# A change to a kernel

A Trainium2 kernel in Tile. Each change is traced through the code before it is run; then its result is given, and at the end why.

## The inputs

From the reference program:

~~~python
kernel_name = 'mk_adj_preln_d1_adj_512_d36d89'
def setup_inputs(seed: int = 0):
    np.random.seed(seed)
    _w = jnp.asarray
    def _rec_inputs():
        import jax
        import jax.numpy as jnp
        _gk = jax.random.key(seed)
        x = -0.0002928 + 1 * jax.random.normal(jax.random.fold_in(_gk, 1), (16, 1024, 512), jnp.float32)
        _w = (1.0 + jnp.arange(1024, dtype=jnp.float32)) ** -0.5
        _w = _w / _w.mean()
        _pij = jnp.clip(0.00390625 * _w[:, None] * _w[None, :], 0.0, 1.0)
        _a = jax.random.uniform(jax.random.fold_in(_gk, 2), (1024, 1024)) < _pij
        _a = jnp.logical_or(_a, jnp.eye(1024, dtype=bool))
        _af = _a.astype(jnp.float32)
        adj = _af
        return x, adj
    x, adj = _rec_inputs()
    def _L0_gnn_setup():
        import jax, jax.numpy as jnp
        import numpy as np
        B, N, D = (4, 2048, 512)
        H, HD = (8, 64)
        key = jax.random.key(seed)
        ks = jax.random.split(key, 6)
        x = jax.random.normal(ks[0], (B, N, D), dtype=jnp.float32)
        adj = (jax.random.uniform(ks[1], (N, N)) < 0.1).astype(jnp.float32)
        adj = jnp.maximum(adj, jnp.eye(N, dtype=jnp.float32))
        s = 0.02
        Wq = jax.random.normal(ks[2], (D, H * HD), dtype=jnp.float32) * s
        Wk = jax.random.normal(ks[3], (D, H * HD), dtype=jnp.float32) * s
        Wv = jax.random.normal(ks[4], (D, H * HD), dtype=jnp.float32) * s
        bq = jnp.zeros((H * HD,), dtype=jnp.float32)
        bk = jnp.zeros((H * HD,), dtype=jnp.float32)
        bv = jnp.zeros((H * HD,), dtype=jnp.float32)
        return {'x': x, 'adj': adj, 'Wq': Wq, 'bq': bq, 'Wk': Wk, 'bk': bk, 'Wv': Wv, 'bv': bv}
    _L0_gnn_all = _L0_gnn_setup()
    _L0_gnn_in = {k: v for k, v in _L0_gnn_all.items() if k in ('Wq', 'bq', 'Wk', 'bk', 'Wv', 'bv', )}
    del _L0_gnn_all
    return {
        "x": x,
        "adj": adj,
        "L0_gnn_Wq": _L0_gnn_in["Wq"],
        "L0_gnn_bq": _L0_gnn_in["bq"],
        "L0_gnn_Wk": _L0_gnn_in["Wk"],
        "L0_gnn_bk": _L0_gnn_in["bk"],
        "L0_gnn_Wv": _L0_gnn_in["Wv"],
        "L0_gnn_bv": _L0_gnn_in["bv"],
    }
~~~

## The kernel

This version passes the check below.

~~~python
from contextlib import ExitStack
import concourse.bass as bass
import concourse.tile as tile
from concourse import mybir
from concourse.bass import ts
from concourse.masks import make_identity
from concourse._compat import with_exitstack
F32 = mybir.dt.float32
I32 = mybir.dt.int32
AF = mybir.ActivationFunctionType
ALU = mybir.AluOpType
AX = mybir.AxisListType
P = 128
H = 8
HD = 64
EPS = 1e-5
BIG = 1e9
SUM_MAX = 2.0**40
SUM_MIN = 2.0**-30
CAPS = (11, 8, 6, 5, 4, 4, 3, 2)
PIECE = 5
PIECES = 17
LIST = CAPS[0] + PIECE * PIECES
UNITS = ((7, 0, 2), (6, 0, 3), (5, 0, 4), (4, 0, 4), (3, 0, 5), (2, 0, 6), (1, 0, 4), (1, 4, 4), (0, 0, 6), (-1, 0, 5), (0, 6, 5))
UMAX = max(n for _, _, n in UNITS)
SLOTS = sum(n for _, _, n in UNITS)
def main_path(tc, x, adj, Wq, bq, Wk, bk, Wv, bv, out, sums, cover):
    nc = tc.nc
    B, N, D = x.shape
    NT = N // P
    DC = D // P
    NU = len(UNITS)
    x_rows = x.rearrange("b n d -> (b n) d")
    out_rows = out.rearrange("b n d -> (b n) d")
    on = bass.IndirectOffsetOnAxis
    with ExitStack() as ctx:
        pool = lambda name, bufs=1, **k: ctx.enter_context(tc.tile_pool(name=name, bufs=bufs, **k))
        const = pool("const")
        xpool = pool("xpool", 14)
        hpool = pool("hpool", 2)
        htpool = pool("htpool", 12)
        kvpool = pool("kvpool", 3)
        gpool = pool("gpool", 3)
        work = pool("work", 2)
        small = pool("small", 4)
        wpool = pool("wpool", 3)
        dram = pool("dram", 3, space=bass.MemoryType.DRAM)
        psum = bass.MemoryType.PSUM
        ps_h = pool("ps_h", 1, space=psum)
        ps_kv = pool("ps_kv", 2, space=psum)
        ps_q = pool("ps_q", 2, space=psum)
        ps_a = pool("ps_a", 2, space=psum)
        ps_n = pool("ps_n", 1, space=psum)
        def adj_tile(name):
            return gpool.tile([P, 4, N], F32, tag="g", name=name)
        adj_a = [adj_tile(f"adj_{g}") for g in range(NT // 4)]
        for t in range(NT):
            nc.sync.dma_start(adj_a[t // 4][:, t % 4, :], adj[ts(t, P), :])
        ident = const.tile([P, P], F32, tag="ident", name="ident")
        make_identity(nc, ident)
        minus_half = const.tile([P, 1], F32, tag="mhalf", name="minus_half")
        nc.gpsimd.memset(minus_half, -0.5)
        rows = gpool.tile([P, 5, N], F32, tag="g", name="rows")
        iota, key_row, rank_row, from_end, junk = (rows[:, k, :] for k in range(5))
        nc.gpsimd.iota(iota, pattern=[[1, N]], base=0, channel_multiplier=0, allow_small_or_imprecise_dtypes=True)
        place = const.tile([P, NT], F32, tag="place", name="place")
        nc.gpsimd.iota(place, pattern=[[P, NT]], base=0, channel_multiplier=1, allow_small_or_imprecise_dtypes=True)
        below = const.tile([P, P], F32, tag="below", name="below")
        nc.vector.tensor_scalar(below, iota[:, :P], place[:, 0:1], None, op0=ALU.is_gt)
        W = {}
        bias = {}
        for name, w, vec in (("k", Wk, bk), ("v", Wv, bv), ("q", Wq, bq)):
            W[name] = const.tile([P, DC, H * HD], F32, tag="w" + name, name="w" + name)
            nc.sync.dma_start(W[name], w.rearrange("(c p) n -> p c n", p=P))
            bias[name] = const.tile([P, H * HD], F32, tag="b" + name, name=f"b{name}_rows")
            nc.sync.dma_start(bias[name], bass.AP(tensor=vec.tensor, offset=vec.offset, ap=[[0, P], [1, H * HD]]))
        degree = const.tile([P, NT], F32, tag="degree", name="degree")
        key = const.tile([P, NT], F32, tag="key", name="key")
        rank = const.tile([P, NT], F32, tag="rank", name="rank")
        perm_f = const.tile([P, NT], F32, tag="perm_f", name="perm_f")
        perm = const.tile([P, NT], I32, tag="perm", name="perm")
        for t in range(NT):
            nc.vector.tensor_scalar(
                junk, adj_a[t // 4][:, t % 4, :], 0.0, None, op0=ALU.not_equal, op1=ALU.add, accum_out=degree[:, t : t + 1]
            )
        nc.vector.scalar_tensor_tensor(key, degree, float(N), place, op0=ALU.mult, op1=ALU.subtract)
        def as_row(row, col, name):
            for half in range(2):
                pt = ps_q.tile([P, 4, P], F32, tag="q", name=f"p_{name}_{half}")
                for j in range(4):
                    t = 4 * half + j
                    nc.tensor.transpose(pt[:, j, :], col[:, t : t + 1].to_broadcast([P, P]), ident)
                nc.scalar.copy(row[:, ts(half, 512)], pt.rearrange("p j q -> p (j q)"))
        as_row(key_row, key, "key_row")
        for t in range(NT):
            nc.vector.tensor_scalar(
                junk, key_row, key[:, t : t + 1], None, op0=ALU.is_gt, op1=ALU.add, accum_out=rank[:, t : t + 1]
            )
        as_row(rank_row, rank, "rank_row")
        for t in range(NT):
            nc.vector.scalar_tensor_tensor(
                junk, rank_row, place[:, t : t + 1], iota, op0=ALU.is_equal, op1=ALU.mult, accum_out=perm_f[:, t : t + 1]
            )
            nc.vector.tensor_copy(perm[:, t : t + 1], perm_f[:, t : t + 1])
        X, HN, HT, KV, ST = {}, {}, {}, {}, {}
        def tile_at(n):
            return n // NT, NT - 1 - n % NT
        def nth(b, t):
            return b * NT + NT - 1 - t
        def load_x(n):
            b, t = tile_at(n)
            X[n] = xpool.tile([P, D], F32, tag="x", name=f"x_{b}_{t}")
            nc.gpsimd.indirect_dma_start(
                out=X[n][:], out_offset=None, in_=x_rows, in_offset=on(ap=perm[:, t : t + 1], axis=0), element_offset=b * N * D
            )
        def stats(n):
            b, t = tile_at(n)
            st = small.tile([P, nc.vector.BN_STATS_DIM], F32, tag="st", name=f"st_{b}_{t}")
            mv = small.tile([P, nc.vector.BN_AGGR_DIM], F32, tag="mv", name=f"mv_{b}_{t}")
            rstd = small.tile([P, 1], F32, tag="rstd", name=f"rstd_{b}_{t}")
            nc.vector.bn_stats(st, X[n])
            nc.vector.bn_aggr(mv, st)
            nc.vector.tensor_scalar_add(rstd, mv[:, 1:2], EPS)
            nc.gpsimd.tensor_tensor(rstd, rstd, minus_half, ALU.pow)
            ST[n] = mv, rstd
        def norm(n):
            b, t = tile_at(n)
            mv, rstd = ST.pop(n)
            shift = small.tile([P, 1], F32, tag="shift", name=f"shift_{b}_{t}")
            nc.vector.scalar_tensor_tensor(shift, mv[:, 0:1], -1.0, rstd, op0=ALU.mult, op1=ALU.mult)
            HN[n] = hpool.tile([P, D], F32, tag="h", name=f"h_{b}_{t}")
            nc.scalar.activation(HN[n], X[n], AF.Relu, bias=shift, scale=rstd)
        def flip(n):
            b, t = tile_at(n)
            hn = HN.pop(n)
            pt = ps_h.tile([P, DC, P], F32, tag="pht", name=f"pht_{b}_{t}")
            for c in range(DC):
                nc.tensor.transpose(pt[:, c, :], hn[:, ts(c, P)], ident)
            HT[n] = htpool.tile([P, DC, P], F32, tag="hT", name=f"hT_{b}_{t}")
            nc.scalar.copy(HT[n], pt)
        def project(pt, name, n):
            for c in range(DC):
                nc.tensor.matmul(pt, HT[n][:, c, :], W[name][:, c, :], start=(c == 0), stop=(c == DC - 1))
        def proj_kv(n):
            b, t = tile_at(n)
            if b not in KV:
                KV[b] = dram.tile([N, 2 * D], F32, tag="kv", name=f"kv_{b}")
            kv = kvpool.tile([P, 2, D], F32, tag="kvt", name=f"kvt_{b}_{t}")
            for j, name in enumerate("kv"):
                pt = ps_kv.tile([P, D], F32, tag="pkv", name=f"p{name}_{b}_{t}")
                project(pt, name, n)
                nc.vector.tensor_tensor(kv[:, j, :], pt, bias[name], ALU.add)
            nc.sync.dma_start(KV[b][ts(t, P), :], kv.rearrange("p j d -> p (j d)"))
        spot = const.tile([P, SLOTS], F32, tag="spot", name="spot")
        index = const.tile([P, SLOTS], I32, tag="index", name="index")
        mask = const.tile([P, SLOTS], F32, tag="mask", name="mask")
        first_col = {}
        col = 0
        for tile_, first, count in UNITS:
            first_col[tile_, first] = col
            col += count
        owner = const.tile([P, P], F32, tag="owner", name="owner")
        owner_t = const.tile([P, P], F32, tag="owner_t", name="owner_t")
        def spread(t, found):
            for tile_, first, count in UNITS:
                if tile_ == t:
                    c = first_col[t, first]
                    nc.vector.tensor_copy(spot[:, c : c + count], found[:, first : first + count])
        def make_lists():
            nc.vector.tensor_scalar(from_end, rank_row, -1.0, float(N), op0=ALU.mult, op1=ALU.add)
            adj_p = [adj_tile(f"adj_sorted_{g}") for g in range(NT // 4)]
            for t in range(NT):
                row = adj_p[t // 4][:, t % 4, :]
                nc.gpsimd.indirect_dma_start(out=row, out_offset=None, in_=adj, in_offset=on(ap=perm[:, t : t + 1], axis=0))
                nc.vector.scalar_tensor_tensor(row, row, 0.0, from_end, op0=ALU.not_equal, op1=ALU.mult)
                if t:
                    found = small.tile([P, 8], F32, tag="found", name=f"found_{t}")
                    nc.vector.max(found, row)
                    spread(t, found)
            row = adj_p[0][:, 0, :]
            found = const.tile([P, LIST + 1], F32, tag="found0", name="found_0")
            for k in range(LIST // 8):
                nc.vector.max(found[:, ts(k, 8)], row)
                if k < LIST // 8 - 1:
                    nc.vector.match_replace(row, found[:, ts(k, 8)], row, 0.0)
            spread(0, found)
            rest = found[:, CAPS[0] : LIST]
            flag = small.tile([P, PIECES], F32, tag="flag", name="flag")
            count = small.tile([P, 1], F32, tag="count", name="count")
            nc.vector.tensor_scalar(
                flag, rest.rearrange("p (c k) -> p c k", k=PIECE)[:, :, 0], 0.0, None, op0=ALU.is_gt, op1=ALU.add, accum_out=count
            )
            before = ps_n.tile([P, 1], F32, tag="n", name="p_before")
            nc.tensor.matmul(before, below, count, start=True, stop=True)
            begin = found[:, LIST : LIST + 1]
            nc.vector.tensor_copy(begin, before)
            end = small.tile([P, 1], F32, tag="end", name="end")
            nc.vector.tensor_tensor(end, begin, count, ALU.add)
            nc.vector.tensor_scalar(owner, iota[:, :P], end, None, op0=ALU.is_lt)
            nc.vector.scalar_tensor_tensor(owner, iota[:, :P], begin, owner, op0=ALU.is_ge, op1=ALU.mult)
            p_ot = ps_h.tile([P, P], F32, tag="pht", name="p_owner_t")
            nc.tensor.transpose(p_ot, owner, ident)
            nc.scalar.copy(owner_t, p_ot)
            width = LIST + 1 - CAPS[0]
            p_list = ps_n.tile([P, width], F32, tag="n", name="p_list")
            nc.tensor.matmul(p_list, owner, found[:, CAPS[0] : LIST + 1], start=True, stop=True)
            part = small.tile([P, 1], F32, tag="part", name="part")
            nc.vector.tensor_tensor(part, place[:, 0:1], p_list[:, width - 1 : width], ALU.subtract)
            pick = small.tile([P, PIECES], F32, tag="pick", name="pick")
            nc.vector.tensor_scalar(pick, iota[:, :PIECES], part, None, op0=ALU.is_equal)
            picked = small.tile([P, PIECES, PIECE], F32, tag="picked", name="picked")
            nc.vector.tensor_tensor(
                picked,
                p_list[:, : PIECES * PIECE].rearrange("p (c k) -> p c k", k=PIECE),
                pick[:, :, None].to_broadcast([P, PIECES, PIECE]),
                ALU.mult,
            )
            c = first_col[-1, 0]
            nc.vector.tensor_reduce(spot[:, c : c + PIECE], picked.rearrange("p c k -> p k c"), AX.X, ALU.add)
            at = small.tile([P, SLOTS], F32, tag="at", name="at")
            nc.vector.tensor_scalar(at, spot, -1.0, float(N), op0=ALU.mult, op1=ALU.add)
            nc.vector.tensor_scalar(index, at, float(N - 1), None, op0=ALU.min)
            nc.vector.tensor_scalar(mask, spot, 0.0, -BIG * HD**0.5, op0=ALU.is_equal, op1=ALU.mult)
            used = small.tile([P, SLOTS], F32, tag="used", name="used")
            nc.vector.tensor_scalar(used, spot, 0.0, None, op0=ALU.is_gt, op1=ALU.add, accum_out=cover[:, 0:1])
            nc.vector.tensor_reduce(cover[:, 1:2], degree, AX.X, ALU.add)
        Q, G, WT, ACC = {}, {}, {}, {}
        def queries(b, t):
            pt = ps_q.tile([P, D], F32, tag="q", name=f"pq_{b}_{t}")
            if t >= 0:
                project(pt, "q", nth(b, t))
                HT.pop(nth(b, t))
            else:
                nc.tensor.matmul(pt, owner, Q[b, 0], start=True, stop=True)
                Q[b, t] = pt
                return
            if t == 0:
                q = Q[b, t] = work.tile([P, D], F32, tag="q0", name=f"q0_{b}")
            else:
                q = Q[b, t] = pt
            nc.vector.tensor_tensor(q, pt, bias["q"], ALU.add)
        def gather(i):
            b, u = divmod(i, NU)
            t, first, count = UNITS[u]
            c = first_col[t, first]
            G[i] = gpool.tile([P, UMAX, 2, D], F32, tag="g", name=f"g_{b}_{u}")
            for s in range(count):
                nc.gpsimd.indirect_dma_start(
                    out=G[i][:, s].rearrange("p j d -> p (j d)"),
                    out_offset=None,
                    in_=KV[b][:],
                    in_offset=on(ap=index[:, c + s : c + s + 1], axis=0),
                )
        def score(i):
            b, u = divmod(i, NU)
            t, first, count = UNITS[u]
            c = first_col[t, first]
            k = G[i][:, :count, 0, :]
            nc.vector.tensor_tensor(k, k, Q[b, t][:, None, :].to_broadcast([P, count, D]), ALU.mult)
            if first == 0:
                WT[b, t] = wpool.tile([P, CAPS[t] if t >= 0 else PIECE, H], F32, tag="w" if t else "w0", name=f"w_{b}_{t}")
            w = WT[b, t][:, first : first + count, :]
            nc.vector.tensor_reduce(w, k.rearrange("p s (h d) -> p s h d", h=H), AX.X, ALU.add)
            nc.vector.tensor_tensor(w, w, mask[:, c : c + count, None].to_broadcast([P, count, H]), ALU.add)
            nc.scalar.activation(w, w, AF.Exp, scale=HD**-0.5)
        ON_ACT = ()
        def weigh(i):
            b, u = divmod(i, NU)
            t, first, count = UNITS[u]
            v = G[i][:, :count, 1, :].rearrange("p s (h d) -> p s h d", h=H)
            w = WT[b, t][:, first : first + count, :]
            if u in ON_ACT:
                for s in range(count):
                    for h in range(H):
                        nc.scalar.mul(v[:, s, h, :], v[:, s, h, :], w[:, s, h : h + 1])
            else:
                nc.vector.tensor_tensor(v, v, w[:, :, :, None].to_broadcast([P, count, H, HD]), ALU.mult)
        BY_REDUCE = (9,)
        def add_up(i):
            b, u = divmod(i, NU)
            t, first, count = UNITS[u]
            v = G.pop(i)[:, :count, 1, :]
            home = max(t, 0)
            units = [k for k, (t_, _, _) in enumerate(UNITS) if max(t_, 0) == home]
            if u == units[0]:
                ACC[b, home] = ps_a.tile([P, D], F32, tag="acc", name=f"acc_{b}_{home}")
            acc = ACC[b, home]
            if u in BY_REDUCE:
                r = work.tile([P, D], F32, tag="r", name=f"r_{b}_{u}")
                nc.vector.tensor_reduce(r, v.rearrange("p s d -> p d s"), AX.X, ALU.add)
                terms = [r]
            else:
                terms = [v[:, s, :] for s in range(count)]
            for k, term in enumerate(terms):
                nc.tensor.matmul(
                    acc,
                    owner_t if t < 0 else ident,
                    term,
                    start=(u == units[0] and k == 0),
                    stop=(u == units[-1] and k == len(terms) - 1),
                )
        def finish(b, t):
            s = sums[:, b * NT + t, :]
            nc.vector.tensor_reduce(s, WT.pop((b, t)).rearrange("p s h -> p h s"), AX.X, ALU.add)
            if t == 0:
                more = small.tile([P, H], F32, tag="more", name=f"more_{b}")
                nc.vector.tensor_reduce(more, WT.pop((b, -1)).rearrange("p s h -> p h s"), AX.X, ALU.add)
                pt = ps_n.tile([P, H], F32, tag="n", name=f"p_more_{b}")
                nc.tensor.matmul(pt, owner_t, more, start=True, stop=True)
                nc.vector.tensor_tensor(s, s, pt, ALU.add)
            nc.vector.tensor_scalar(s, s, 2.0**-60, None, op0=ALU.max)
            inv = small.tile([P, H], F32, tag="inv", name=f"inv_{b}_{t}")
            nc.vector.reciprocal(inv, s)
            o = work.tile([P, D], F32, tag="o", name=f"o_{b}_{t}")
            nc.vector.tensor_mul(
                o.rearrange("p (h d) -> p h d", h=H),
                ACC.pop((b, t)).rearrange("p (h d) -> p h d", h=H),
                inv[:, :, None].to_broadcast([P, H, HD]),
            )
            nc.gpsimd.tensor_tensor(o, o, X.pop(nth(b, t)), ALU.add)
            nc.gpsimd.indirect_dma_start(
                out=out_rows, out_offset=on(ap=perm[:, t : t + 1], axis=0), in_=o[:], in_offset=None, element_offset=b * N * D
            )
        tiles = B * NT
        done = [0]
        def ahead(n):
            if n + 3 < tiles:
                load_x(n + 3)
            if n + 2 < tiles:
                stats(n + 2)
            if n + 1 < tiles:
                flip(n + 1)
            proj_kv(n)
            if n + 2 < tiles:
                norm(n + 2)
        def go_ahead(target):
            while done[0] < min(tiles, target):
                ahead(done[0])
                done[0] += 1
        for n in range(min(3, tiles)):
            load_x(n)
        for n in range(min(2, tiles)):
            stats(n)
            norm(n)
        flip(0)
        make_lists()
        LEAD = 2
        with tc.manual_schedule(engines={mybir.EngineType.PE, mybir.EngineType.DVE, mybir.EngineType.Activation, mybir.EngineType.Pool}):
            go_ahead(NT + LEAD)
            total = B * NU
            gather(0)
            gather(1)
            queries(0, UNITS[0][0])
            passed = 0
            for i in range(total):
                b, u = divmod(i, NU)
                if u == 0:
                    passed = 0
                passed += UNITS[u][2]
                score(i)
                if i:
                    weigh(i - 1)
                go_ahead(NT * (b + 1) + LEAD + NT * passed // SLOTS)
                if i + 1 < total:
                    nb, nu = divmod(i + 1, NU)
                    nt = UNITS[nu][0]
                    if (nb, nt) not in Q:
                        queries(nb, nt)
                if i:
                    add_up(i - 1)
                if i + 2 < total:
                    gather(i + 2)
                if i:
                    pb, pu = divmod(i - 1, NU)
                    home = max(UNITS[pu][0], 0)
                    if pu == NU - 1 or max(UNITS[pu + 1][0], 0) != home:
                        finish(pb, home)
            weigh(total - 1)
            add_up(total - 1)
            finish(B - 1, 0)
def general_path(tc, x, adj, Wq, bq, Wk, bk, Wv, bv, out):
    nc = tc.nc
    B, N, D = x.shape
    NT, NH, DC = N // P, N // 512, D // P
    TH = NT // NH
    with ExitStack() as ctx:
        pool = lambda name, bufs=1, **k: ctx.enter_context(tc.tile_pool(name=name, bufs=bufs, **k))
        const = pool("g_const")
        one = pool("g_one")
        work = pool("g_work", 2)
        ps = pool("g_ps", 2, space=bass.MemoryType.PSUM)
        ident = const.tile([P, P], F32, tag="ident", name="g_ident")
        make_identity(nc, ident)
        minus_half = const.tile([P, 1], F32, tag="mhalf", name="g_minus_half")
        nc.gpsimd.memset(minus_half, -0.5)
        W, bias = {}, {}
        for name, w, vec in (("k", Wk, bk), ("q", Wq, bq), ("v", Wv, bv)):
            W[name] = const.tile([P, DC, H * HD], F32, tag="w" + name, name="g_w" + name)
            nc.sync.dma_start(W[name], w.rearrange("(c p) n -> p c n", p=P))
            if name == "v":
                bias[name] = const.tile([P, H * HD], F32, tag="bv", name="g_bv_rows")
                src = bass.AP(tensor=vec.tensor, offset=vec.offset, ap=[[0, P], [1, H * HD]])
            else:
                bias[name] = const.tile([P, DC], F32, tag="b" + name, name=f"g_b{name}_cols")
                src = vec.rearrange("(c p) -> p c", p=P)
            nc.sync.dma_start(bias[name], src)
        mask = const.tile([P, NT, N], F32, tag="mask", name="g_mask")
        for t in range(NT):
            nc.sync.dma_start(mask[:, t, :], adj[ts(t, P), :])
            nc.vector.tensor_scalar(mask[:, t, :], mask[:, t, :], 0.0, BIG, op0=ALU.is_equal, op1=ALU.mult)
        with tc.For_i(0, B, 1) as b:
            X = one.tile([P, NT, D], F32, tag="x", name="g_x")
            nc.sync.dma_start(X, x[bass.ds(b, 1), :, :].rearrange("o (t p) d -> p (o t) d", p=P))
            HT = one.tile([P, DC, N], F32, tag="hT", name="g_hT")
            for t in range(NT):
                st = work.tile([P, nc.vector.BN_STATS_DIM], F32, tag="st", name=f"g_st_{t}")
                mv = work.tile([P, nc.vector.BN_AGGR_DIM], F32, tag="mv", name=f"g_mv_{t}")
                rstd = work.tile([P, 1], F32, tag="rstd", name=f"g_rstd_{t}")
                nc.vector.bn_stats(st, X[:, t, :])
                nc.vector.bn_aggr(mv, st)
                nc.vector.tensor_scalar_add(rstd, mv[:, 1:2], EPS)
                nc.gpsimd.tensor_tensor(rstd, rstd, minus_half, ALU.pow)
                hn = work.tile([P, D], F32, tag="hn", name=f"g_hn_{t}")
                nc.vector.tensor_scalar(hn, X[:, t, :], mv[:, 0:1], rstd, op0=ALU.subtract, op1=ALU.mult)
                pt = ps.tile([P, DC, P], F32, tag="a", name=f"g_pht_{t}")
                for c in range(DC):
                    nc.tensor.transpose(pt[:, c, :], hn[:, ts(c, P)], ident)
                nc.scalar.activation(HT[:, :, ts(t, P)], pt, AF.Relu)
            QT = one.tile([P, DC, N], F32, tag="qT", name="g_qT")
            KT = one.tile([P, DC, N], F32, tag="kT", name="g_kT")
            V = one.tile([P, NT, H * HD], F32, tag="v", name="g_v")
            for name, dst in (("q", QT), ("k", KT)):
                for p in range(DC):
                    for hf in range(NH):
                        acc = ps.tile([P, 512], F32, tag="a", name=f"g_p{name}_{p}_{hf}")
                        for c in range(DC):
                            nc.tensor.matmul(acc, W[name][:, c, ts(p, P)], HT[:, c, ts(hf, 512)], start=(c == 0), stop=(c == DC - 1))
                        d, bcol = dst[:, p, ts(hf, 512)], bias[name][:, p : p + 1]
                        if name == "q":
                            nc.vector.tensor_scalar(d, acc, bcol, -(HD**-0.5), op0=ALU.add, op1=ALU.mult)
                        else:
                            nc.scalar.activation(d, acc, AF.Identity, bias=bcol)
            for t in range(NT):
                acc = ps.tile([P, 512], F32, tag="a", name=f"g_pv_{t}")
                for c in range(DC):
                    nc.tensor.matmul(acc, HT[:, c, ts(t, P)], W["v"][:, c, :], start=(c == 0), stop=(c == DC - 1))
                nc.vector.tensor_add(V[:, t, :], acc, bias["v"])
            for it in range(NT):
                inv = work.tile([P, H], F32, tag="sum", name=f"g_sum_{it}")
                o = work.tile([P, D], F32, tag="o", name=f"g_o_{it}")
                for h in range(H):
                    p, rows = h // 2, slice((h % 2) * HD, (h % 2) * HD + HD)
                    sc = ps.tile([P, NH, 512], F32, tag="s", name=f"g_s_{it}_{h}", bufs=1)
                    for hf in range(NH):
                        nc.tensor.matmul(sc[:, hf, :], QT[rows, p, ts(it, P)], KT[rows, p, ts(hf, 512)], start=True, stop=True)
                    s = work.tile([P, N], F32, tag="S", name=f"g_S_{it}_{h}")
                    nmax = work.tile([P, 1], F32, tag="nmax", name=f"g_nmax_{it}_{h}")
                    nc.vector.tensor_tensor_reduce(
                        s, sc.rearrange("p a b -> p (a b)"), mask[:, it, :], 1.0, 3.0e38, ALU.add, ALU.min, nmax
                    )
                    nc.scalar.activation(s, s, AF.Exp, bias=nmax, scale=-1.0, accum_out=inv[:, h : h + 1])
                    pt = work.tile([P, NT, P], F32, tag="PT", name=f"g_PT_{it}_{h}")
                    for g in range(NT // 4):
                        pp = ps.tile([P, 4, P], F32, tag="a", name=f"g_pt_{it}_{h}_{g}")
                        for j in range(4):
                            nc.tensor.transpose(pp[:, j, :], s[:, ts(4 * g + j, P)], ident)
                        nc.vector.tensor_copy(pt[:, 4 * g : 4 * g + 4, :], pp)
                    po = ps.tile([P, HD], F32, tag="o", name=f"g_po_{it}_{h}")
                    for t in range(NT):
                        nc.tensor.matmul(po, pt[:, t, :], V[:, t, ts(h, HD)], start=(t == 0), stop=(t == NT - 1))
                    nc.vector.tensor_copy(o[:, ts(h, HD)], po)
                nc.vector.reciprocal(inv, inv)
                nc.vector.tensor_mul(
                    o.rearrange("p (h d) -> p h d", h=H),
                    o.rearrange("p (h d) -> p h d", h=H),
                    inv[:, :, None].to_broadcast([P, H, HD]),
                )
                nc.vector.tensor_add(o, o, X[:, it, :])
                nc.sync.dma_start(out[bass.ds(b, 1), ts(it, P), :].rearrange("o p d -> p (o d)"), o)
def all_rows_fine(tc, pool, sums, cover, count):
    nc = tc.nc
    flat = sums.rearrange("p i s -> p (i s)")
    both = pool.tile([P, 4], F32, tag="c_both", name="c_both")
    nc.vector.tensor_reduce(both[:, 0:1], flat, AX.X, ALU.add)
    nc.vector.tensor_reduce(both[:, 1:2], flat, AX.X, ALU.min)
    nc.vector.tensor_scalar(both[:, 0:1], both[:, 0:1], SUM_MAX, None, op0=ALU.is_lt)
    nc.vector.tensor_scalar(both[:, 1:2], both[:, 1:2], SUM_MIN, None, op0=ALU.is_gt)
    nc.vector.tensor_copy(both[:, 2:4], cover)
    ones = pool.tile([P, 1], F32, tag="c_ones", name="c_ones")
    nc.gpsimd.memset(ones, 1.0)
    with tc.tile_pool(name="c_ps", bufs=1, space=bass.MemoryType.PSUM) as ps:
        n = ps.tile([1, 4], F32, tag="n", name="c_n")
        nc.tensor.matmul(n, ones, both, start=True, stop=True)
        got = pool.tile([1, 4], F32, tag="c_got", name="c_got")
        nc.vector.tensor_copy(got, n)
        nc.vector.tensor_tensor(got[:, 2:3], got[:, 2:3], got[:, 3:4], ALU.subtract)
        total = pool.tile([1, 1], F32, tag="c_total", name="c_total")
        nc.vector.tensor_reduce(total, got[:, 0:3], AX.X, ALU.add)
        nc.vector.tensor_scalar(count, total, 2.0 * P, None, op0=ALU.is_equal)
@with_exitstack
def gnn_attention_kernel(
    ctx: ExitStack,
    tc: tile.TileContext,
    x: bass.AP,
    adj: bass.AP,
    Wq: bass.AP,
    bq: bass.AP,
    Wk: bass.AP,
    bk: bass.AP,
    Wv: bass.AP,
    bv: bass.AP,
    out: bass.AP,
):
    B, N, D = x.shape
    keep = ctx.enter_context(tc.tile_pool(name="keep", bufs=1))
    sums = keep.tile([P, B * (N // P), H], F32, tag="sums", name="sums")
    cover = keep.tile([P, 2], F32, tag="cover", name="cover")
    main_path(tc, x, adj, Wq, bq, Wk, bk, Wv, bv, out, sums, cover)
    fine = keep.tile([1, 1], I32, tag="fine", name="fine")
    with tc.tile_pool(name="c_sb", bufs=1) as pool:
        all_rows_fine(tc, pool, sums, cover, fine)
    ok = tc.nc.values_load(fine, min_val=0, max_val=1)
    with tc.If(ok == 0):
        general_path(tc, x, adj, Wq, bq, Wk, bk, Wv, bv, out)
_INS = ["x", "adj", "L0_gnn_Wq", "L0_gnn_bq", "L0_gnn_Wk", "L0_gnn_bk", "L0_gnn_Wv", "L0_gnn_bv"]
_OUTS = [((16, 1024, 512), "float32")]
def kernel(**inputs):
    import numpy as _np
    import concourse.bacc as _bacc
    import concourse.tile as _tile
    from concourse import mybir as _mybir
    from concourse.bass_utils import run_bass_kernel_spmd as _run
    nc = _bacc.Bacc("TRN2", target_bir_lowering=False, num_devices=1)
    arrays, args = {}, []
    for name in _INS:
        a = _np.ascontiguousarray(inputs[name])
        arrays[f"in_{name}_dram"] = a
        args.append(nc.dram_tensor(f"in_{name}_dram", a.shape, _mybir.dt.from_np(a.dtype), kind="ExternalInput").ap())
    for i, (shape, dtype) in enumerate(_OUTS):
        dt = _mybir.dt.from_np(_np.dtype(dtype))
        args.append(nc.dram_tensor(f"out_{i}_dram", shape, dt, kind="ExternalOutput").ap())
    with _tile.TileContext(nc) as tc:
        gnn_attention_kernel(tc, *args)
    r = _run(nc, [arrays], core_ids=[0])
    got = tuple(r.results[0][f"out_{i}_dram"] for i in range(len(_OUTS)))
    return got[0]
~~~

## The check

Each version is built for the chip and then run in the instruction-level simulator with its race detector on. The run must end, and the outputs must be finite and agree with the reference within bounds. A version can fail by a data race, a semaphore race, a deadlock, NaN or inf, wrong values, a read of memory that it has not written, or a refusal by the build. The simulator fills memory that was never written with NaN and refuses most reads of bytes that still belong to an earlier tile. Tile gives a tile its slot at its first write; tiles of one tag take their slots in the order in which the code first writes them, while other ready work may be reordered; a deadlock over slots is found when the kernel is built.

## Change 1, to the kernel above

~~~diff
--- before.py
+++ after.py
@@ -17,13 +17,29 @@
 BIG = 1e9
 SUM_MAX = 2.0**40
 SUM_MIN = 2.0**-30
-CAPS = (11, 8, 6, 5, 4, 4, 3, 2)
-PIECE = 5
-PIECES = 17
+CAPS = (12, 8, 6, 5, 4, 4, 3, 2)
+PIECE = 4
+PIECES = 21
 LIST = CAPS[0] + PIECE * PIECES
-UNITS = ((7, 0, 2), (6, 0, 3), (5, 0, 4), (4, 0, 4), (3, 0, 5), (2, 0, 6), (1, 0, 4), (1, 4, 4), (0, 0, 6), (-1, 0, 5), (0, 6, 5))
+UNITS = (
+    (7, 0, 2),
+    (6, 0, 3),
+    (5, 0, 4),
+    (4, 0, 4),
+    (3, 0, 3),
+    (3, 3, 2),
+    (2, 0, 3),
+    (2, 3, 3),
+    (1, 0, 4),
+    (1, 4, 4),
+    (0, 0, 4),
+    (-1, 0, 4),
+    (0, 4, 4),
+    (0, 8, 4),
+)
 UMAX = max(n for _, _, n in UNITS)
 SLOTS = sum(n for _, _, n in UNITS)
+BY_VECTOR = (10, 11, 12)
 def main_path(tc, x, adj, Wq, bq, Wk, bk, Wv, bv, out, sums, cover):
     nc = tc.nc
     B, N, D = x.shape
@@ -36,21 +52,20 @@
     with ExitStack() as ctx:
         pool = lambda name, bufs=1, **k: ctx.enter_context(tc.tile_pool(name=name, bufs=bufs, **k))
         const = pool("const")
-        xpool = pool("xpool", 14)
+        xpool = pool("xpool", 15)
         hpool = pool("hpool", 2)
-        htpool = pool("htpool", 12)
+        htpool = pool("htpool", 13)
         kvpool = pool("kvpool", 3)
-        gpool = pool("gpool", 3)
+        gpool = pool("gpool", 5)
         work = pool("work", 2)
         small = pool("small", 4)
-        wpool = pool("wpool", 3)
         dram = pool("dram", 3, space=bass.MemoryType.DRAM)
         psum = bass.MemoryType.PSUM
         ps_h = pool("ps_h", 1, space=psum)
         ps_kv = pool("ps_kv", 2, space=psum)
         ps_q = pool("ps_q", 2, space=psum)
         ps_a = pool("ps_a", 2, space=psum)
-        ps_n = pool("ps_n", 1, space=psum)
+        ps_w = pool("ps_w", 1, space=psum)
         def adj_tile(name):
             return gpool.tile([P, 4, N], F32, tag="g", name=name)
         adj_a = [adj_tile(f"adj_{g}") for g in range(NT // 4)]
@@ -60,8 +75,9 @@
         make_identity(nc, ident)
         minus_half = const.tile([P, 1], F32, tag="mhalf", name="minus_half")
         nc.gpsimd.memset(minus_half, -0.5)
-        rows = gpool.tile([P, 5, N], F32, tag="g", name="rows")
-        iota, key_row, rank_row, from_end, junk = (rows[:, k, :] for k in range(5))
+        rows = gpool.tile([P, 4, N], F32, tag="g", name="rows")
+        iota, key_row, rank_row, from_end = (rows[:, k, :] for k in range(4))
+        junk = gpool.tile([P, N], F32, tag="g", name="junk")
         nc.gpsimd.iota(iota, pattern=[[1, N]], base=0, channel_multiplier=0, allow_small_or_imprecise_dtypes=True)
         place = const.tile([P, NT], F32, tag="place", name="place")
         nc.gpsimd.iota(place, pattern=[[P, NT]], base=0, channel_multiplier=1, allow_small_or_imprecise_dtypes=True)
@@ -141,22 +157,26 @@
         def project(pt, name, n):
             for c in range(DC):
                 nc.tensor.matmul(pt, HT[n][:, c, :], W[name][:, c, :], start=(c == 0), stop=(c == DC - 1))
-        def proj_kv(n):
+        KVT, PT = {}, {}
+        def proj_kv(n, j):
+            b, t = tile_at(n)
+            PT[n, j] = ps_kv.tile([P, D], F32, tag="pkv", name=f"p{'kv'[j]}_{b}_{t}")
+            project(PT[n, j], "kv"[j], n)
+        def store_kv(n, j):
             b, t = tile_at(n)
             if b not in KV:
                 KV[b] = dram.tile([N, 2 * D], F32, tag="kv", name=f"kv_{b}")
-            kv = kvpool.tile([P, 2, D], F32, tag="kvt", name=f"kvt_{b}_{t}")
-            for j, name in enumerate("kv"):
-                pt = ps_kv.tile([P, D], F32, tag="pkv", name=f"p{name}_{b}_{t}")
-                project(pt, name, n)
-                nc.vector.tensor_tensor(kv[:, j, :], pt, bias[name], ALU.add)
-            nc.sync.dma_start(KV[b][ts(t, P), :], kv.rearrange("p j d -> p (j d)"))
+            if j == 0:
+                KVT[n] = kvpool.tile([P, 2, D], F32, tag="kvt", name=f"kvt_{b}_{t}")
+            nc.vector.tensor_tensor(KVT[n][:, j, :], PT.pop((n, j)), bias["kv"[j]], ALU.add)
+            if j == 1:
+                nc.sync.dma_start(KV[b][ts(t, P), :], KVT.pop(n).rearrange("p j d -> p (j d)"))
         spot = const.tile([P, SLOTS], F32, tag="spot", name="spot")
         index = const.tile([P, SLOTS], I32, tag="index", name="index")
         mask = const.tile([P, SLOTS], F32, tag="mask", name="mask")
         first_col = {}
         col = 0
-        for tile_, first, count in UNITS:
+        for tile_, first, count in sorted(UNITS):
             first_col[tile_, first] = col
             col += count
         owner = const.tile([P, P], F32, tag="owner", name="owner")
@@ -166,23 +186,27 @@
                 if tile_ == t:
                     c = first_col[t, first]
                     nc.vector.tensor_copy(spot[:, c : c + count], found[:, first : first + count])
-        def make_lists():
-            nc.vector.tensor_scalar(from_end, rank_row, -1.0, float(N), op0=ALU.mult, op1=ALU.add)
-            adj_p = [adj_tile(f"adj_sorted_{g}") for g in range(NT // 4)]
-            for t in range(NT):
-                row = adj_p[t // 4][:, t % 4, :]
-                nc.gpsimd.indirect_dma_start(out=row, out_offset=None, in_=adj, in_offset=on(ap=perm[:, t : t + 1], axis=0))
-                nc.vector.scalar_tensor_tensor(row, row, 0.0, from_end, op0=ALU.not_equal, op1=ALU.mult)
-                if t:
-                    found = small.tile([P, 8], F32, tag="found", name=f"found_{t}")
-                    nc.vector.max(found, row)
-                    spread(t, found)
-            row = adj_p[0][:, 0, :]
-            found = const.tile([P, LIST + 1], F32, tag="found0", name="found_0")
-            for k in range(LIST // 8):
-                nc.vector.max(found[:, ts(k, 8)], row)
-                if k < LIST // 8 - 1:
-                    nc.vector.match_replace(row, found[:, ts(k, 8)], row, 0.0)
+        ADJ = {}
+        found0 = const.tile([P, LIST + 1], F32, tag="found0", name="found_0")
+        def sorted_rows(t):
+            if t % 4 == 0:
+                ADJ[t // 4] = adj_tile(f"adj_sorted_{t // 4}")
+            row = ADJ[t // 4][:, t % 4, :]
+            nc.gpsimd.indirect_dma_start(out=row, out_offset=None, in_=adj, in_offset=on(ap=perm[:, t : t + 1], axis=0))
+        def list_of(t):
+            row = ADJ[t // 4][:, t % 4, :]
+            nc.vector.scalar_tensor_tensor(row, row, 0.0, from_end, op0=ALU.not_equal, op1=ALU.mult)
+            if t:
+                found = small.tile([P, 8], F32, tag="found", name=f"found_{t}")
+                nc.vector.max(found, row)
+                spread(t, found)
+        def longest(k):
+            row = ADJ[0][:, 0, :]
+            nc.vector.max(found0[:, ts(k, 8)], row)
+            if k < LIST // 8 - 1:
+                nc.vector.match_replace(row, found0[:, ts(k, 8)], row, 0.0)
+        def pieces():
+            found = found0
             spread(0, found)
             rest = found[:, CAPS[0] : LIST]
             flag = small.tile([P, PIECES], F32, tag="flag", name="flag")
@@ -190,7 +214,7 @@
             nc.vector.tensor_scalar(
                 flag, rest.rearrange("p (c k) -> p c k", k=PIECE)[:, :, 0], 0.0, None, op0=ALU.is_gt, op1=ALU.add, accum_out=count
             )
-            before = ps_n.tile([P, 1], F32, tag="n", name="p_before")
+            before = ps_h.tile([P, 1], F32, tag="pht", name="p_before")
             nc.tensor.matmul(before, below, count, start=True, stop=True)
             begin = found[:, LIST : LIST + 1]
             nc.vector.tensor_copy(begin, before)
@@ -202,7 +226,7 @@
             nc.tensor.transpose(p_ot, owner, ident)
             nc.scalar.copy(owner_t, p_ot)
             width = LIST + 1 - CAPS[0]
-            p_list = ps_n.tile([P, width], F32, tag="n", name="p_list")
+            p_list = ps_h.tile([P, width], F32, tag="pht", name="p_list")
             nc.tensor.matmul(p_list, owner, found[:, CAPS[0] : LIST + 1], start=True, stop=True)
             part = small.tile([P, 1], F32, tag="part", name="part")
             nc.vector.tensor_tensor(part, place[:, 0:1], p_list[:, width - 1 : width], ALU.subtract)
@@ -224,26 +248,34 @@
             used = small.tile([P, SLOTS], F32, tag="used", name="used")
             nc.vector.tensor_scalar(used, spot, 0.0, None, op0=ALU.is_gt, op1=ALU.add, accum_out=cover[:, 0:1])
             nc.vector.tensor_reduce(cover[:, 1:2], degree, AX.X, ALU.add)
-        Q, G, WT, ACC = {}, {}, {}, {}
+        Q, PQ, G, ACC = {}, {}, {}, {}
+        scores = ps_w.tile([P, SLOTS, H], F32, tag="w", name="scores")
+        weights = const.tile([P, SLOTS, H], F32, tag="weights", name="weights")
+        tiles = B * NT
+        total = B * NU
+        def unit(i):
+            b, u = divmod(i, NU)
+            t, first, count = UNITS[u]
+            c = first_col[t, first]
+            return b, t, slice(c, c + count), c, count
+        def heads(v):
+            return v.rearrange("p s (h d) -> p s h d", h=H)
         def queries(b, t):
-            pt = ps_q.tile([P, D], F32, tag="q", name=f"pq_{b}_{t}")
+            pt = PQ[b, t] = ps_q.tile([P, D], F32, tag="q", name=f"pq_{b}_{t}")
             if t >= 0:
                 project(pt, "q", nth(b, t))
                 HT.pop(nth(b, t))
             else:
                 nc.tensor.matmul(pt, owner, Q[b, 0], start=True, stop=True)
-                Q[b, t] = pt
-                return
+        def add_bias(b, t):
+            pt = Q[b, t] = PQ.pop((b, t))
             if t == 0:
-                q = Q[b, t] = work.tile([P, D], F32, tag="q0", name=f"q0_{b}")
-            else:
-                q = Q[b, t] = pt
-            nc.vector.tensor_tensor(q, pt, bias["q"], ALU.add)
+                Q[b, t] = work.tile([P, D], F32, tag="q0", name=f"q0_{b}")
+            if t >= 0:
+                nc.vector.tensor_tensor(Q[b, t], pt, bias["q"], ALU.add)
         def gather(i):
-            b, u = divmod(i, NU)
-            t, first, count = UNITS[u]
-            c = first_col[t, first]
-            G[i] = gpool.tile([P, UMAX, 2, D], F32, tag="g", name=f"g_{b}_{u}")
+            b, t, w, c, count = unit(i)
+            G[i] = gpool.tile([P, UMAX, 2, D], F32, tag="g", name=f"g_{b}_{i % NU}")
             for s in range(count):
                 nc.gpsimd.indirect_dma_start(
                     out=G[i][:, s].rearrange("p j d -> p (j d)"),
@@ -251,61 +283,56 @@
                     in_=KV[b][:],
                     in_offset=on(ap=index[:, c + s : c + s + 1], axis=0),
                 )
-        def score(i):
-            b, u = divmod(i, NU)
-            t, first, count = UNITS[u]
-            c = first_col[t, first]
+        def multiply(i):
+            b, t, w, c, count = unit(i)
             k = G[i][:, :count, 0, :]
             nc.vector.tensor_tensor(k, k, Q[b, t][:, None, :].to_broadcast([P, count, D]), ALU.mult)
-            if first == 0:
-                WT[b, t] = wpool.tile([P, CAPS[t] if t >= 0 else PIECE, H], F32, tag="w" if t else "w0", name=f"w_{b}_{t}")
-            w = WT[b, t][:, first : first + count, :]
-            nc.vector.tensor_reduce(w, k.rearrange("p s (h d) -> p s h d", h=H), AX.X, ALU.add)
-            nc.vector.tensor_tensor(w, w, mask[:, c : c + count, None].to_broadcast([P, count, H]), ALU.add)
-            nc.scalar.activation(w, w, AF.Exp, scale=HD**-0.5)
-        ON_ACT = ()
-        def weigh(i):
-            b, u = divmod(i, NU)
-            t, first, count = UNITS[u]
-            v = G[i][:, :count, 1, :].rearrange("p s (h d) -> p s h d", h=H)
-            w = WT[b, t][:, first : first + count, :]
-            if u in ON_ACT:
+        def score(i):
+            b, t, w, c, count = unit(i)
+            sc = scores[:, w, :]
+            nc.vector.tensor_reduce(sc, heads(G[i][:, :count, 0, :]), AX.X, ALU.add)
+            nc.vector.tensor_tensor(sc, sc, mask[:, w, None].to_broadcast([P, count, H]), ALU.add)
+            nc.scalar.activation(weights[:, w, :], sc, AF.Exp, scale=HD**-0.5)
+            if i % NU in BY_VECTOR:
+                nc.scalar.activation(sc, sc, AF.Exp, scale=HD**-0.5)
+            else:
+                v = heads(G[i][:, :count, 1, :])
                 for s in range(count):
                     for h in range(H):
-                        nc.scalar.mul(v[:, s, h, :], v[:, s, h, :], w[:, s, h : h + 1])
-            else:
-                nc.vector.tensor_tensor(v, v, w[:, :, :, None].to_broadcast([P, count, H, HD]), ALU.mult)
-        BY_REDUCE = (9,)
+                        nc.scalar.activation(v[:, s, h, :], v[:, s, h, :], AF.Identity, scale=weights[:, c + s, h : h + 1])
+        def weigh(i):
+            b, t, w, c, count = unit(i)
+            v = G[i][:, :count, 1, :]
+            if i % NU in BY_VECTOR:
+                nc.vector.tensor_tensor(heads(v), heads(v), scores[:, w, :, None].to_broadcast([P, count, H, HD]), ALU.mult)
+            if count == 4 and b < B - 1:
+                nc.vector.tensor_tensor(v[:, 0:2], v[:, 0:2], v[:, 2:4], ALU.add)
         def add_up(i):
-            b, u = divmod(i, NU)
-            t, first, count = UNITS[u]
+            b, t, w, c, count = unit(i)
+            u = i % NU
             v = G.pop(i)[:, :count, 1, :]
             home = max(t, 0)
             units = [k for k, (t_, _, _) in enumerate(UNITS) if max(t_, 0) == home]
             if u == units[0]:
                 ACC[b, home] = ps_a.tile([P, D], F32, tag="acc", name=f"acc_{b}_{home}")
-            acc = ACC[b, home]
-            if u in BY_REDUCE:
-                r = work.tile([P, D], F32, tag="r", name=f"r_{b}_{u}")
-                nc.vector.tensor_reduce(r, v.rearrange("p s d -> p d s"), AX.X, ALU.add)
-                terms = [r]
-            else:
-                terms = [v[:, s, :] for s in range(count)]
-            for k, term in enumerate(terms):
+            count = 2 if count == 4 and b < B - 1 else count
+            for s in range(count):
                 nc.tensor.matmul(
-                    acc,
+                    ACC[b, home],
                     owner_t if t < 0 else ident,
-                    term,
-                    start=(u == units[0] and k == 0),
-                    stop=(u == units[-1] and k == len(terms) - 1),
+                    v[:, s, :],
+                    start=(u == units[0] and s == 0),
+                    stop=(u == units[-1] and s == count - 1),
                 )
         def finish(b, t):
             s = sums[:, b * NT + t, :]
-            nc.vector.tensor_reduce(s, WT.pop((b, t)).rearrange("p s h -> p h s"), AX.X, ALU.add)
+            c = first_col[t, 0]
+            nc.vector.tensor_reduce(s, weights[:, c : c + CAPS[t], :].rearrange("p s h -> p h s"), AX.X, ALU.add)
             if t == 0:
                 more = small.tile([P, H], F32, tag="more", name=f"more_{b}")
-                nc.vector.tensor_reduce(more, WT.pop((b, -1)).rearrange("p s h -> p h s"), AX.X, ALU.add)
-                pt = ps_n.tile([P, H], F32, tag="n", name=f"p_more_{b}")
+                c = first_col[-1, 0]
+                nc.vector.tensor_reduce(more, weights[:, c : c + PIECE, :].rearrange("p s h -> p h s"), AX.X, ALU.add)
+                pt = ps_h.tile([P, H], F32, tag="pht", name=f"p_more_{b}")
                 nc.tensor.matmul(pt, owner_t, more, start=True, stop=True)
                 nc.vector.tensor_tensor(s, s, pt, ALU.add)
             nc.vector.tensor_scalar(s, s, 2.0**-60, None, op0=ALU.max)
@@ -321,62 +348,98 @@
             nc.gpsimd.indirect_dma_start(
                 out=out_rows, out_offset=on(ap=perm[:, t : t + 1], axis=0), in_=o[:], in_offset=None, element_offset=b * N * D
             )
-        tiles = B * NT
-        done = [0]
-        def ahead(n):
-            if n + 3 < tiles:
-                load_x(n + 3)
-            if n + 2 < tiles:
-                stats(n + 2)
-            if n + 1 < tiles:
-                flip(n + 1)
-            proj_kv(n)
-            if n + 2 < tiles:
-                norm(n + 2)
-        def go_ahead(target):
-            while done[0] < min(tiles, target):
-                ahead(done[0])
-                done[0] += 1
+        HALVES = (0, 1, 1, 1, 1, 0, 1, 1, 2, 1, 2, 2, 2, 1)
+        HALVES_0 = (1, 1, 2, 2, 2, 1, 2, 2, 2, 1, 2, 2, 2, 1)
+        def pending(h):
+            n, j = divmod(h, 2)
+            before, after = [], []
+            if j == 0:
+                if n + 2 < tiles:
+                    before.append((stats, n + 2))
+                if n + 1 < tiles:
+                    before.append((flip, n + 1))
+            else:
+                if n + 3 < tiles:
+                    before.append((load_x, n + 3))
+                if n + 2 < tiles:
+                    after.append((norm, n + 2))
+            return before, after
+        def run(calls):
+            for f, *args in calls:
+                f(*args)
         for n in range(min(3, tiles)):
             load_x(n)
-        for n in range(min(2, tiles)):
-            stats(n)
-            norm(n)
-        flip(0)
-        make_lists()
-        LEAD = 2
         with tc.manual_schedule(engines={mybir.EngineType.PE, mybir.EngineType.DVE, mybir.EngineType.Activation, mybir.EngineType.Pool}):
-            go_ahead(NT + LEAD)
-            total = B * NU
-            gather(0)
-            gather(1)
+            nc.vector.tensor_scalar(from_end, rank_row, -1.0, float(N), op0=ALU.mult, op1=ALU.add)
+            for n in range(min(2, tiles)):
+                stats(n)
+                norm(n)
+            for t in range(NT):
+                sorted_rows(t)
+            flip(0)
+            lists = [(list_of, t) for t in range(NT)] + [(longest, k) for k in range(LIST // 8)]
+            for h in range(2 * NT):
+                before, after = pending(h)
+                run(before)
+                proj_kv(*divmod(h, 2))
+                run(lists[: 2 if h % 2 else 1])
+                lists = lists[2 if h % 2 else 1 :]
+                store_kv(*divmod(h, 2))
+                run(after)
+            run(lists)
+            pieces()
+            for i in range(3):
+                gather(i)
             queries(0, UNITS[0][0])
-            passed = 0
+            add_bias(0, UNITS[0][0])
+            half = 2 * NT
+            ended = None
             for i in range(total):
                 b, u = divmod(i, NU)
-                if u == 0:
-                    passed = 0
-                passed += UNITS[u][2]
-                score(i)
+                nb, nu = divmod(i + 1, NU)
+                new_tile = i + 1 < total and (nb, UNITS[nu][0]) not in Q
+                last = min(2 * tiles, half + (HALVES if b else HALVES_0)[u])
+                todo = list(range(half, last))
+                half = last
+                if i + 3 < total:
+                    gather(i + 3)
                 if i:
                     weigh(i - 1)
-                go_ahead(NT * (b + 1) + LEAD + NT * passed // SLOTS)
-                if i + 1 < total:
-                    nb, nu = divmod(i + 1, NU)
-                    nt = UNITS[nu][0]
-                    if (nb, nt) not in Q:
-                        queries(nb, nt)
+                k = 0
+                for k, h in enumerate(todo):
+                    before, after = pending(h)
+                    run(before)
+                    proj_kv(*divmod(h, 2))
+                    if k == 0:
+                        multiply(i)
+                    elif k == 1:
+                        score(i)
+                    store_kv(*divmod(h, 2))
+                    run(after)
+                if len(todo) < 1:
+                    multiply(i)
+                if new_tile and UNITS[nu][0] >= 0:
+                    queries(nb, UNITS[nu][0])
                 if i:
                     add_up(i - 1)
-                if i + 2 < total:
-                    gather(i + 2)
+                if len(todo) < 2:
+                    score(i)
+                if new_tile:
+                    if UNITS[nu][0] < 0:
+                        queries(nb, UNITS[nu][0])
+                    add_bias(nb, UNITS[nu][0])
+                if ended:
+                    finish(*ended)
+                    ended = None
                 if i:
                     pb, pu = divmod(i - 1, NU)
                     home = max(UNITS[pu][0], 0)
                     if pu == NU - 1 or max(UNITS[pu + 1][0], 0) != home:
-                        finish(pb, home)
+                        ended = pb, home
             weigh(total - 1)
             add_up(total - 1)
+            if ended:
+                finish(*ended)
             finish(B - 1, 0)
 def general_path(tc, x, adj, Wq, bq, Wk, bk, Wv, bv, out):
     nc = tc.nc
~~~

### Trace

1. The diff in order.
- Constants: `CAPS[0]` 12, `PIECE` 4, `PIECES` 21, fourteen `UNITS`, `BY_VECTOR`.
- Pools: `xpool` 15, `htpool` 13, `gpool` 5; `wpool` goes; `ps_n` becomes `ps_w`.
- `rows` shrinks to four rows, and `junk` becomes its own `g` tile.
- `proj_kv` is split into projection and `store_kv`; `first_col` uses sorted units.
- `make_lists` is split into `sorted_rows`, `list_of`, `longest`, `pieces`; small PSUM tiles move to tag `pht`.
- `scores` (PSUM) and `weights` (SBUF) replace `WT`; `queries` is split from `add_bias`.
- `score`, `weigh`, `add_up`, `finish` are rewritten; ScalarE scales v outside `BY_VECTOR`.
- The main loop uses `HALVES`, gathers three units ahead and delays `finish` through `ended`.

2. Lists. LIST = 12 + 4·21 = 96, so `longest` runs 12 times and fills 0..95; column 96 is `begin`. Counts sum to 2+3+4+4+3+2+3+3+4+4+4+4+4+4 = 48. Sorted order gives columns 0 for (-1,0), 4, 8 and 12 for tile 0, then 16 for (1,0). Each tile's units are contiguous, so `weights[:, c : c + CAPS[t], :]` in `finish` covers exactly that tile.

3. SBUF, per partition in bytes. gpool 5·16384 = 81920; xpool 30720; hpool 4096; htpool 26624; kvpool 12288. const is about 35520 (weights matrices 24576, biases 6144, `weights` 1536, the rest small). work has q0 and o, 8192. small is about 4·1248 = 4992. keep is about 4160. The sum is 208512 against about 208 KiB. It fits by about 4.3 KB.

4. PSUM. Pools take 1+2+2+2+1 = 8 banks. `scores` is 48·8·4 = 1536 bytes, in one bank. The PSUM page of the Trainium skill allows VectorE one PSUM tensor input and fp32 writes: the mask add takes `sc` from PSUM and `mask` from SBUF, `multiply` takes Q from PSUM (for tile 0 from the SBUF tile q0) and k from SBUF, and `weigh` takes `scores` from PSUM and v from SBUF. All are legal. VectorE and ScalarE share the `scores` bank, but Tile orders two engines within one tile.

5. Do the g slots last? Before the loop: adj_a twice, `rows`, `junk`, then two sorted tiles, the second reusing a slot whose degree reads are already traced. In trip i, `gather(i + 3)` needs i-1, i, i+1, i+2 and i+3, which is five. `add_up(i - 2)` came in trip i-1. Five slots serve.

6. Is KV complete before its gather? `gather(i + 3)` at u = 11 reads the next batch. HALVES_0 through u = 10 sums to 18, so half = 16+18 = 34, past 32. All of HALVES_0 sums to 23, so batch 1 starts at half 39. HALVES through u = 10 sums to 11, giving 50, past 48. HALVES totals 16, so the lead stays constant. KV of the batch being read is fully stored in code order.

7. HT slots. Flips run ahead at even h with n+1. In batch 0 at u = 13, h = 38 is n = 19, so `flip(20)`: 21 flipped, 8 already popped by `queries`, 13 live. That fills `htpool` exactly. In batch 1 at u = 13, h = 54 flips 28: 29 - 16 = 13 again. It holds.

8. X slots. A tile lives from `load_x` until `finish`, which reads it in `nc.gpsimd.tensor_tensor(o, o, X.pop(nth(b, t)), ALU.add)`. Loads are 0, 1, 2 at first, then n+3 at each odd h. After h = 15, X[10] is loaded, 11 in all. Finishes come two trips after the tile's last unit, since `ended` is set at the end of trip i for unit i-1 and used in trip i+1.
Batch 0, live count at some of the loads:
- i = 2, h = 19: 13 loaded, none finished.
- i = 4, h = 23: 15 loaded, 2 finished, 13 live.
- i = 9, h = 31: 19 loaded, 5 finished, 14 live; then tile 2 finishes, making 6.
- i = 11, h = 35: 21 loaded, 6 finished, 15 live; then tile 1 finishes, making 7.
- i = 12, h = 37: X[21], 22 loaded, 7 finished, 15 live. The pool is full.

9. When is X[7], tile 0 of batch 0, released? Unit 13 is its last. At i = 14, `pu == NU - 1` sets `ended = pb, home`, after the `if ended:` test of that trip. So `finish(0, 0)` runs in trip 15, after the todo loop. What does trip 15 load first? It is b = 1, u = 1; half is 39 because HALVES[0] = 0, and HALVES[1] = 1 gives todo = [39]. h = 39 is n = 19, j = 1, and `before.append((load_x, n + 3))` runs `load_x(22)`. Live tiles would be X[7]..X[22], which is sixteen, against fifteen slots.

10. Can the order be escaped? `load_x` is `nc.gpsimd.indirect_dma_start`, and the add reading X[7] is also on GpSimd. `manual_schedule` names `EngineType.Pool`, so the load stands before that add on the same queue. The load's slot needs the release of some X, and X[7] is the earliest live one; X[8] onward wait for batch 1 and batch 2 finishes that come later still. The load waits for an instruction behind it.

11. Is the count itself sound? The earlier schedule tests it: done reaches 18 at the end of batch 0, X[20] is loaded, 21 - 7 = 14 live with `xpool` at 14. At the next trip the target is still 18, so nothing loads before `finish(0, 0)`. The same accounting fits that version exactly and leaves this one a slot short.

12. Remaining places. ps_q: at a new tile, the tile two back has had all its `multiply` calls. `PQ` is popped into `Q` by `add_bias` before the next trip's `multiply`, and owner's product reads Q[b, 0] in SBUF. `weigh` pairs four terms and `add_up` then takes two, for b < 15. In-place scaling by `AF.Identity` reads the SBUF `weights` written just before. These close.

13. Weighing. The shortage of X slots at trip 15 occurs on every schedule that keeps the Pool order, and it is a cycle over slots that the build meets before any values exist. No earlier fault was found; the space total fits. The forecast is a deadlock over `xpool`, at `load_x(22)` before `finish(0, 0)`.

Verdict before the run: it deadlocks (chance of passing: 6 in 100).

### Result

The version deadlocked.

~~~text
DeadlockException: Deadlock detected!
Tile x_2_1_1834 (needed by I-1837, InstDMACopy from kernel.py::129) is waiting for a slot of tag 'x' of pool 'xpool' (bufs=15); all of that tag's slots are held by x_0_0_485, x_1_0_1188, x_1_1_1046, x_1_2_944, x_1_3_841, x_1_4_760, x_1_5_606, x_1_6_569, x_1_7_527, x_2_2_1681, x_2_3_1615, x_2_4_1561, x_2_5_1453, x_2_6_1364, x_2_7_1267.
Tile pq_1_3_2012 (needed by I-2013, InstMatmult from kernel.py::159) is waiting for a slot of tag 'q' of pool 'ps_q' (bufs=2); all of that tag's slots are held by pq_1_4_1930, pq_1_5_1850.
If the tiles on a line above must be live at the same time, raise bufs= for their tag or give some of them another tag.
  line 605, in kernel: with _tile.TileContext(nc) as tc:
~~~

## Trying a fix

Step 9 found this: `x_2_1_1834` is X[22], refused while fifteen tiles, `x_0_0_485` to `x_2_2_1681`, hold `xpool`. The `pq_1_3_2012` line follows from it: in trip 16 `stats(22)` precedes the `multiply` that would free `pq_1_5_1850`. A sixteenth slot is needed.

~~~diff
--- before.py
+++ after.py
@@ -53,5 +53,5 @@
         pool = lambda name, bufs=1, **k: ctx.enter_context(tc.tile_pool(name=name, bufs=bufs, **k))
         const = pool("const")
-        xpool = pool("xpool", 15)
+        xpool = pool("xpool", 16)
         hpool = pool("hpool", 2)
         htpool = pool("htpool", 13)
~~~

Recounted through batch 1, the live X tiles peak at 16 when trip u = 1 loads, then stay at or below 15; each later batch repeats that with 16 halves. The extra 2048 bytes raise the total from 208512 to 210560 of about 208 KiB. The counts for `htpool`, `ps_q`, `ps_a` and `gpool` close too. The remaining risk is space left uncounted, or a value fault that the deadlock hid. Chance of passing: 85 in 100.

The patched version passed the check.

The pass confirms that sixteen `xpool` slots end the deadlock, the `ps_q` wait included; the patched version was not run on a chip. The patch cures the fault, keeps the whole change and gives up 2048 bytes. The forecast's "each later batch repeats that with 16 halves" is too wide: batch 14 starts at half 247 of 256 and takes nine, and batch 15 takes none.

## Why change 1 failed

The rule comes from the code: `manual_schedule` names Pool, so a load that needs a slot must not stand ahead of the GpSimd add that frees the only slot it can take. Before the change, `finish(pb, home)` ran in the trip of the tile's last `add_up`, and `go_ahead` asked for no load before it at that batch boundary.

On a chip. The build stops while the instructions are being ordered, so no program exists and nothing reaches a chip.

The trace in hindsight. The forecast was right. Steps 8 to 10 decided it and hold: the live count of 15 at trip 12, the delayed `finish(0, 0)`, and the sixteenth load ahead of it on the same queue.

The trace did not foresee the `ps_q` line, but step 12's view of those two slots holds without the `xpool` block. The pass of the patched version settles for the check the doubts over space, the five g slots, the thirteen HT slots and the PSUM operands.

To carry over. When loads are moved earlier or a tile's last reader is delayed in a manually ordered schedule, count the live tiles at each load across the batch boundary, and see whether the release stands behind that load on the same queue.
